# A change to a kernel

A Trainium2 kernel in Tile. Each change is traced through the code before it is run; then its result is given, and at the end why.

## The kernel

This version passes the check below. Parts that the changes do not touch are left out, as marked.

~~~python
import math
from contextlib import ExitStack
from functools import partial
import concourse.bass as bass
import concourse.tile as tile
from concourse import mybir
from concourse.masks import make_identity
from concourse._compat import with_exitstack
F32 = mybir.dt.float32
AF = mybir.ActivationFunctionType
ALU = mybir.AluOpType
AX = mybir.AxisListType
PSUM = bass.MemoryType.PSUM
DRAM = bass.MemoryType.DRAM
P = 128
D = 128
B = 2
T = 1024
NT = T // P
TB = 512
NB = T // TB
H = 16
HD = D // H
NS = 4
NG = 4
EPS = 1e-5
BIG = 3.0e38
# ... lines 28 to 32 left out
WX = 4 * I1H + 2 * D
NBLK = (B * T * K1 + E1 * (P - 1)) // P
NTT = B * NT
W = 512
NEAR = 3 * P
RAD = 128
@with_exitstack
def fused_layers_kernel(ctx: ExitStack, tc: tile.TileContext, a: dict, out: bass.AP):
    nc = tc.nc
    const = ctx.enter_context(tc.tile_pool(name="const", bufs=1))
    l1w = ctx.enter_context(tc.tile_pool(name="w1pool", bufs=1, side="right"))
    moe_pool = tc.tile_pool(name="moe", bufs=2, side="right")
    moe = moe_pool.__enter__()
    dram = ctx.enter_context(tc.tile_pool(name="dram", bufs=1, space=DRAM))
    psum = {}
    def psum_pools(n_big, n_acc, n_ffn, n_sm):
        held = ExitStack()
        for name, n in (("big", n_big), ("acc", n_acc), ("ffn", n_ffn), ("sm", n_sm)):
            if n:
                psum[name] = held.enter_context(tc.tile_pool(name=f"ps_{name}{n_sm}", bufs=n, space=PSUM))
        return held
    def big():
        return psum["big"].tile([P, 2, TB], F32, tag="big", name="big")
    def acc():
        return psum["acc"].tile([P, TB], F32, tag="acc", name="acc")
    def small():
        if "sm" not in psum:
            return big()[:, 0, :]
        return psum["sm"].tile([P, TB], F32, tag="sm", name="sm")
    def quads(t):
        return t.rearrange("p (i c) -> p i c", c=P)
    banks = psum_pools(3, 1, 1, 0)
    l0_pool = tc.tile_pool(name="l0", bufs=1)
    l0 = l0_pool.__enter__()
    def load(pool, name, shape, src=None):
        t = pool.tile(shape, F32, tag=name, name=name, bufs=1)
        nc.sync.dma_start(t, a[name] if src is None else src)
        return t
    def load_row(pool, name, n):
        return load(pool, name, [P, n], a[name].partition_broadcast(P))
    xs = [l0.tile([P, NT, D], F32, tag=f"x{b}", name=f"x{b}") for b in range(B)]
# ... lines 74 to 96 left out
    sdw = moe.tile([P, 3, D], F32, tag="sdw", name="sdw", bufs=1)
# ... lines 98 to 103 left out
    pos = const.tile([P, 2 * RAD], F32, tag="pos", name="pos")
    for m in range(H):
        nc.sync.dma_start(pos[m * HD:(m + 1) * HD, :], a["posT"])
    ident = const.tile([P, P], F32, tag="ident", name="ident")
    make_identity(nc, ident)
    mask = const.tile([P, NS], F32, tag="mask", name="mask")
    nc.vector.tensor_reduce(
        mask, ident.rearrange("p (r s d) -> p s r d", r=NG, s=NS), AX.XY, ALU.add
    )
    def sign(src, name):
        pos_ = const.tile([P, 1], F32, tag=name + "p", name=name + "p")
        neg_ = const.tile([P, 1], F32, tag=name + "n", name=name + "n")
        sg = const.tile([P, 1], F32, tag=name + "s", name=name + "s")
        nc.vector.tensor_scalar(pos_, src, 0.0, None, ALU.is_gt)
        nc.vector.tensor_scalar(neg_, src, 0.0, None, ALU.is_lt)
        nc.vector.tensor_sub(sg, pos_, neg_)
        return sg
    sq, sk, sv = sign(bvq, "sq"), sign(bvk, "sk"), sign(bvv, "sv")
    sqk = const.tile([P, 1], F32, tag="sqk", name="sqk")
    nc.vector.tensor_mul(sqk, sq, sk)
    mqk = const.tile([P, NS], F32, tag="mqk", name="mqk")
    nc.vector.tensor_scalar(mqk, mask, sqk, None, ALU.mult)
    msv = const.tile([P, NS], F32, tag="msv", name="msv")
    nc.vector.tensor_scalar(msv, mask, sv, None, ALU.mult)
    posd = const.tile([P, 2 * RAD], F32, tag="posd", name="posd")
    lo_col, hi_col = pos[:, RAD:RAD + 1], pos[:, RAD - 1:RAD]
# ... lines 130 to 132 left out
    is_aux = const.tile([P, NS], F32, tag="is_aux", name="is_aux")
    not_aux = const.tile([P, NS], F32, tag="not_aux", name="not_aux")
    pick = const.tile([P, D], F32, tag="pick", name="pick")
    for s in range(NS):
        rows = ident.rearrange("p (r c) -> p r c", r=NG)[:, :, aux[s]:aux[s] + 1]
        nc.vector.tensor_reduce(is_aux[:, s:s + 1], rows, AX.XY, ALU.add)
        nc.vector.tensor_copy(
            pick.rearrange("p (r s d) -> p r s d", r=NG, s=NS)[:, :, s, :],
            rows.to_broadcast([P, NG, HD]),
        )
    nc.vector.tensor_scalar(not_aux, is_aux, -1.0, 1.0, ALU.mult, ALU.add)
    k_add = const.tile([P, 2, NS], F32, tag="k_add", name="k_add")
    for i, col in enumerate((lo_col, hi_col)):
        nc.vector.tensor_scalar(k_add[:, i, :], not_aux, col, None, ALU.mult)
        nc.vector.tensor_add(k_add[:, i, :], k_add[:, i, :], is_aux)
    rev = const.tile([P, E0], F32, tag="rev", name="rev")
    nc.gpsimd.iota(rev, [[-1, E0]], base=E0, channel_multiplier=0,
                   allow_small_or_imprecise_dtypes=True)
    ahead = l1w.tile([P, P], F32, tag="ahead", name="ahead")
    ones = l1w.tile([P, P], F32, tag="ones", name="ones")
    nc.gpsimd.memset(ones, 1.0)
    nc.gpsimd.affine_select(out=ahead, in_=ones, pattern=[[1, P]], compare_op=ALU.is_ge, fill=0.0,
                            base=-1, channel_multiplier=-1)
    lower = l1w.tile([P, E1, E1], F32, tag="lower", name="lower")
    nc.gpsimd.memset(lower, 1.0)
    nc.gpsimd.affine_select(out=lower, in_=lower, pattern=[[1, E1], [-1, E1]], compare_op=ALU.is_ge,
                            fill=0.0, base=-1, channel_multiplier=0)
    row_no = l1w.tile([P, 1], F32, tag="row_no", name="row_no")
    nc.gpsimd.iota(row_no, [[0, 1]], base=0, channel_multiplier=1, allow_small_or_imprecise_dtypes=True)
    filled = l1w.tile([P, NTT], F32, tag="filled", name="filled")
    nc.gpsimd.iota(filled, [[P, NTT]], base=0, channel_multiplier=0, allow_small_or_imprecise_dtypes=True)
    block_no = l1w.tile([P, NBLK], F32, tag="block_no", name="block_no")
    nc.gpsimd.iota(block_no, [[1, NBLK]], base=0, channel_multiplier=0, allow_small_or_imprecise_dtypes=True)
    zeros = const.tile([P, D], F32, tag="zeros", name="zeros")
    nc.gpsimd.memset(zeros, 0.0)
    def layernorm(x, xn, pool):
        st = pool.tile([P, NT, 6], F32, tag="ln_st", name="ln_st")
        mv = pool.tile([P, NT, 2], F32, tag="ln_mv", name="ln_mv")
# ... lines 171 to 173 left out
        var = pool.tile([P, NT], F32, tag="ln_var", name="ln_var")
        root = pool.tile([P, NT], F32, tag="ln_root", name="ln_root")
        t = pool.tile([P, NT], F32, tag="ln_t", name="ln_t")
        rstd = pool.tile([P, NT], F32, tag="ln_rstd", name="ln_rstd")
# ... lines 178 to 189 left out
    def transpose_tokens(xn, xT):
        for q in range(NB):
            ps = quads(small())
            for i in range(4):
                t = 4 * q + i
                nc.tensor.transpose(ps[:, i, :], xn[:, t * D:(t + 1) * D], ident)
            dst = quads(xT[:, q * TB:(q + 1) * TB])
            if q % 2:
                nc.scalar.copy(dst, ps)
            else:
                nc.vector.tensor_copy(dst, ps)
    def spread(col, n):
        return col.unsqueeze(2).to_broadcast([P, col.shape[1], n])
    def top_k(work, n_rows, n, k, pool, tag, each=None):
        picked = None if each else pool.tile([P, n_rows, n], F32, tag=tag + "p", name=tag + "p")
        best = pool.tile([P, n_rows], F32, tag=tag + "b", name=tag + "b")
        eq = pool.tile([P, n_rows, n], F32, tag=tag + "e", name=tag + "e")
        order = rev[:, E0 - n:E0].unsqueeze(1).to_broadcast([P, n_rows, n])
        for j in range(k):
            yield
            nc.vector.tensor_reduce(best, work, AX.X, ALU.max)
            nc.vector.tensor_tensor(eq, work, spread(best, n), ALU.is_equal)
            nc.vector.tensor_tensor(eq, eq, order, ALU.mult)
            yield
            nc.vector.tensor_reduce(best, eq, AX.X, ALU.max)
            if each:
                one = each[j]
            elif j == 0:
                one = picked
            else:
                one = pool.tile([P, n_rows, n], F32, tag=tag + "o", name=tag + "o")
            nc.vector.tensor_tensor(one, eq, spread(best, n), ALU.is_equal)
            if j and not each:
                nc.vector.tensor_add(picked, picked, one)
            if j < k - 1:
                nc.vector.scalar_tensor_tensor(work, one, -BIG, work, ALU.mult, ALU.add)
        return picked
    def top_groups(sc, n, g, k, pool, tag):
        v = sc.rearrange("p t (g m) -> p (t g) m", g=g)
        names = ["hi", "lo", "hj", "lj"]
        t = {m: pool.tile([P, NT * g], F32, tag=tag + m, name=tag + m) for m in names}
        nc.vector.tensor_tensor(t["hi"], v[:, :, 0], v[:, :, 1], ALU.max)
        nc.vector.tensor_tensor(t["lo"], v[:, :, 0], v[:, :, 1], ALU.min)
        nc.vector.tensor_tensor(t["hj"], v[:, :, 2], v[:, :, 3], ALU.max)
        nc.vector.tensor_tensor(t["lj"], v[:, :, 2], v[:, :, 3], ALU.min)
        yield
        nc.vector.tensor_tensor(t["lo"], t["lo"], t["lj"], ALU.max)
        nc.vector.tensor_tensor(t["lj"], t["hi"], t["hj"], ALU.min)
        nc.vector.tensor_tensor(t["lo"], t["lo"], t["lj"], ALU.max)
        nc.vector.tensor_tensor(t["hi"], t["hi"], t["hj"], ALU.max)
        gs = pool.tile([P, NT, g], F32, tag=tag + "gs", name=tag + "gs")
        nc.vector.tensor_add(gs.rearrange("p t g -> p (t g)"), t["hi"], t["lo"])
        return (yield from top_k(gs, NT, g, k, pool, tag + "k"))
    def gate_logits(xT, w, n):
        ps = small()[:, 0:NT * n].rearrange("p (t n) -> p t n", n=n)
        for i in range(NT):
            nc.tensor.matmul(ps[:, i, :], xT[:, i * P:(i + 1) * P], w, start=True, stop=True)
        return ps
    def combine_weights_out(cw, n, pool, rows, b):
        cwT = pool.tile([n, T], F32, tag="cwT", name="cwT", bufs=2)
        for q in range(NB):
            ps = quads(small())
            for i in range(4):
                nc.tensor.transpose(ps[0:n, i, :], cw[:, 4 * q + i, :], ident)
            nc.vector.tensor_copy(quads(cwT[:, q * TB:(q + 1) * TB]), ps[0:n])
        nc.sync.dma_start(rows[:, b * T:(b + 1) * T], cwT)
        return cwT
    def keep_rows(eng, dst, y, rows, first):
        if first:
            eng.tensor_scalar(dst, y, rows, None, ALU.mult)
        else:
            eng.scalar_tensor_tensor(dst, y, rows, dst, ALU.mult, ALU.add)
    units, opened, closed = [], [], [0]
    later = []
    def ffn_block(parts, xT, tok, yT, bias_mm, out_bias):
        held = {}
        for i, part in enumerate(parts):
            units.append((part, xT, tok, held, i == 0, i == len(parts) - 1, yT, bias_mm, out_bias))
    def open_unit():
        (m, wa, wb, w2m, ba, bb, rows), xT, tok = units[len(opened)][:3]
        if rows is not None:
            cb = moe.tile([P, TB], F32, tag="cb", name="cb", bufs=3)
            for lo, hi, src in rows:
                nc.sync.dma_start(cb[lo:hi, :], src[tok:tok + TB].partition_broadcast(hi - lo))
        hh = big()
        nc.tensor.matmul(hh[0:m, 0, :], wa, xT, start=True, stop=True)
        nc.tensor.matmul(hh[0:m, 1, :], wb, xT, start=True, stop=True)
        sg = moe.tile([P, TB], F32, tag="sg", name="sg")
        t = moe.tile([P, TB], F32, tag="t", name="t")
        h = moe.tile([P, TB], F32, tag="h", name="h", bufs=4)
        if ba is None:
            nc.scalar.activation(sg[0:m], hh[0:m, 0, :], AF.Sigmoid)
            nc.vector.tensor_mul(t[0:m], hh[0:m, 0, :], sg[0:m])
            nc.vector.tensor_mul(h[0:m], hh[0:m, 1, :], t[0:m])
        else:
            nc.scalar.activation(sg[0:m], hh[0:m, 0, :], AF.Sigmoid, bias=ba)
            nc.vector.scalar_tensor_tensor(t[0:m], hh[0:m, 0, :], ba, sg[0:m], ALU.add, ALU.mult)
            nc.vector.scalar_tensor_tensor(h[0:m], hh[0:m, 1, :], bb, t[0:m], ALU.add, ALU.mult)
        if rows is not None:
            nc.gpsimd.tensor_mul(h[0:m], h[0:m], cb[0:m])
        opened.append(h)
    def close_unit():
        (m, _, _, w2m, _, _, _), _, _, held, first, last, yT, bias_mm, out_bias = units[closed[0]]
        h = opened[closed[0]]
        opened[closed[0]] = None
        closed[0] += 1
        if first:
            held["y"] = psum["ffn"].tile([P, TB], F32, tag="ffn", name="ffn")
        y = held["y"]
        nc.tensor.matmul(y, w2m, h[0:m], start=first, stop=last and bias_mm is None)
        if last:
            yT = yT()
            if bias_mm is not None:
                nc.tensor.matmul(y, bias_mm[0], bias_mm[1], start=False, stop=True)
            if out_bias is not None:
                nc.vector.tensor_scalar(yT, y, out_bias, None, ALU.add)
            else:
                nc.scalar.copy(yT, y)
    cw0_rows = dram.tile([E0, B * T], F32, tag="cw0", name="cw0")
    slots_x = dram.tile([NBLK * P, D], F32, tag="slots_x", name="slots_x")
    wx = dram.tile([E1 * P, WX], F32, tag="wx", name="wx")
    slots_y = dram.tile([NBLK * P, D], F32, tag="slots_y", name="slots_y")
    xn0, xT0, cwT0 = {}, {}, {}
    def normed0(b):
        xn0[b] = l0.tile([P, T], F32, tag=f"xn{b}", name=f"xn{b}")
        layernorm(xs[b], xn0[b], l0)
    def turned0(b):
        xT0[b] = l0.tile([P, T], F32, tag=f"xT{b}", name=f"xT{b}")
        transpose_tokens(xn0[b], xT0[b])
    def gate0(b):
        ps = gate_logits(xT0[b], gw, E0)
        sc = l0.tile([P, NT, E0], F32, tag="sc", name="sc")
        red = l0.tile([P, NT], F32, tag="red", name="red")
        work = l0.tile([P, NT, E0], F32, tag="work", name="work")
        nc.vector.tensor_tensor(sc, ps, gb.unsqueeze(1).to_broadcast([P, NT, E0]), ALU.add)
        nc.vector.tensor_reduce(red, sc, AX.X, ALU.max)
        nc.vector.tensor_tensor(sc, sc, spread(red, E0), ALU.subtract)
        nc.scalar.activation(sc, sc, AF.Exp)
        nc.vector.tensor_reduce(red, sc, AX.X, ALU.add)
        nc.vector.reciprocal(red, red)
        nc.vector.tensor_tensor(sc, sc, spread(red, E0), ALU.mult)
        keep = yield from top_groups(sc, E0, G0, KG0, l0, "g0")
        drop = l0.tile([P, NT, G0], F32, tag="drop", name="drop")
        nc.vector.tensor_scalar(drop, keep, -1.0, BIG, ALU.add, ALU.mult)
        wide = [P, NT * G0, E0 // G0]
        kw = keep.rearrange("p t g -> p (t g)").unsqueeze(2).to_broadcast(wide)
        dw = drop.rearrange("p t g -> p (t g)").unsqueeze(2).to_broadcast(wide)
        w4 = work.rearrange("p t (g m) -> p (t g) m", g=G0)
        nc.vector.tensor_tensor(w4, sc.rearrange("p t (g m) -> p (t g) m", g=G0), kw, ALU.mult)
        nc.vector.tensor_tensor(w4, w4, dw, ALU.add)
        picked = yield from top_k(work, NT, E0, K0, l0, "e0")
        nc.vector.tensor_mul(picked, picked, sc)
        yield
        cwT0[b] = combine_weights_out(picked, E0, l0, cw0_rows, b)
    def blocks0(b):
        parts = [
            (P, w1[:, m * P:(m + 1) * P], w3[:, m * P:(m + 1) * P], w2[:, m, :], b1[:, m:m + 1],
             b3[:, m:m + 1], [(0, I0, cw0_rows[2 * m]), (I0, P, cw0_rows[2 * m + 1])])
            for m in range(M0)
        ] + [(P, sw1, sw3, sw2, sb1, sb3, None)]
        def output(q):
            yT0[b, q] = moe.tile([P, TB], F32, tag="yT", name="yT")
            return yT0[b, q]
        for q in range(NB):
            ffn_block(parts, xT0[b][:, q * TB:(q + 1) * TB], b * T + q * TB, partial(output, q),
                      (b2, cwT0[b][:, q * TB:(q + 1) * TB]), sb2)
    attn0, yT0, masked, y_of, at_of = {}, {}, {}, {}, {}
    steps0 = [(b, s, q, kt) for b in range(B) for s in range(NS) for q in range(NB)
              for kt in range(4 * (q + 1))]
    def scores0(i):
        b, s, q, kt = steps0[i]
        if kt == q == 0:
            masked[b, s] = l0.tile([P, T], F32, tag="qm", name="qm", bufs=2)
            nc.vector.tensor_scalar(masked[b, s], xT0[b], mqk[:, s:s + 1], None, ALU.mult)
            if s == 0:
                attn0[b] = l0.tile([P, T], F32, tag="attn", name="attn", bufs=2)
        off = max(0, kt * P - q * TB)
        halves = [big(), big()]
        for r in (2, 3, 0, 1):
            g = slice(32 * r, 32 * r + 32)
            nc.tensor.matmul(
                halves[r // 2][:, r % 2, off:TB], xT0[b][g, kt * P:(kt + 1) * P],
                masked[b, s][g, q * TB + off:(q + 1) * TB], start=True, stop=True,
            )
        at = l0.tile([P, NG, TB], F32, tag="at", name="at", bufs=2)
# ... lines 375 to 385 left out
        b, s, q, kt = steps0[i]
# ... lines 387 to 390 left out
        y, at = y_of[b, s, q], at_of.pop(i)
# ... lines 392 to 399 left out
    def added0(b):
        for q in range(NB):
            nc.gpsimd.tensor_add(yT0[b, q], yT0[b, q], attn0[b][:, q * TB:(q + 1) * TB])
    def merged0(b):
        x2s[b] = const.tile([P, NT, D], F32, tag=f"x2{b}", name=f"x2{b}")
        for q in range(NB):
            ps = quads(small())
            for i in range(4):
                nc.tensor.transpose(ps[:, i, :], yT0[b, q][:, i * P:(i + 1) * P], ident)
            nc.vector.tensor_add(x2s[b][:, 4 * q:4 * q + 4, :], xs[b][:, 4 * q:4 * q + 4, :], ps)
        xn1[b] = const.tile([P, T], F32, tag=f"xn1{b}", name="xn1")
        layernorm(x2s[b], xn1[b], l0)
    def turned1(b):
        xT1[b] = const.tile([P, T], F32, tag=f"xT1{b}", name=f"xT1{b}")
        transpose_tokens(xn1[b], xT1[b])
    chosen = [l1w.tile([P, NTT, E1], F32, tag=f"chosen{j}", name=f"chosen{j}") for j in range(K1)]
    share = l1w.tile([P, NTT, K1], F32, tag="share", name="share")
    def gate1(b):
        ps = gate_logits(xT1[b], gate_w, E1)
        sc = l1w.tile([P, NT, E1], F32, tag="sc", name="sc1")
        sf = l1w.tile([P, NT, E1], F32, tag="sf", name="sf1")
        red = l1w.tile([P, NT], F32, tag="red", name="red1")
# ... lines 422 to 439 left out
    slot_of = l1w.tile([P, NTT, K1], U32, tag="slot_of", name="slot_of")
    weight_row = l1w.tile([P, NBLK], U32, tag="weight_row", name="weight_row")
    def sort1():
        wide = [P, NTT, E1]
        some = l1w.tile(wide, F32, tag="some", name="some")
        at = l1w.tile(wide, F32, tag="at", name="at1")
        count = l1w.tile([P, 4, E1], F32, tag="count", name="count")
        n_tok, n_blk, start_, end_ = (count[:, i, :] for i in range(4))
        slot = l1w.tile([P, NTT, K1], F32, tag="slot", name="slot")
# ... lines 449 to 453 left out
        ps = small()
# ... lines 455 to 482 left out
        row = l1w.tile([P, NBLK], F32, tag="row", name="row")
# ... lines 484 to 493 left out
    def clear(i):
        n = min(4, NBLK - 4 * i)
        nc.sync.dma_start(slots_x[4 * i * P:(4 * i + n) * P, :].rearrange("(i p) d -> p i d", p=P),
                          zeros.unsqueeze(1).to_broadcast([P, n, D]))
    def regroup(i):
        by_row = wx.rearrange("(e p) w -> p e w", p=P)
        if i < 2:
            nc.sync.dma_start(by_row[:, :, i * I1:(i + 1) * I1],
                              a[("gproj", "uproj")[i]].rearrange("p (e w) -> p e w", e=E1))
        else:
            c = slice(2 * I1 + (i - 2) * D, 2 * I1 + (i - 1) * D)
            nc.sync.dma_start(wx.rearrange("(e p) w -> e p w", p=P)[:, 0:I1H, c],
                              a["dproj"].rearrange("(e j p) d -> j e p d", j=2, p=I1H)[i - 2])
            nc.sync.dma_start(by_row[I1H:P, :, c], zeros[I1H:P].unsqueeze(1).to_broadcast([P - I1H, E1, D]))
    scatters, fetched, last_exp = [], {}, {}
    def paced(d):
        tc.add_manual_dep(d.ins, last_exp["name"], mybir.DependencyInfo(
            mybir.DependencyClass.Sync, mybir.DependencyReason.SCHED_ONLY), reason="pace")
    def scatter(i):
        t, j = i // K1, i % K1
        x = xn1[t // NT][:, (t % NT) * D:(t % NT + 1) * D]
        d = nc.gpsimd.indirect_dma_start(
            slots_x[:, :], bass.IndirectOffsetOnAxis(ap=slot_of[:, t, j:j + 1], axis=0), x, None
        )
        tc.declare_no_dep(d.ins, group="scatters", reason="every choice has a slot of its own")
        tc.add_to_no_dep_group("scatters", d.ins)
        scatters.append(d.ins.name)
        paced(d)
    def gather(i):
        t, j = i // K1, i % K1
        y = pools["late"].tile([P, D], F32, tag="got", name="got", bufs=6)
        d = nc.gpsimd.indirect_dma_start(
            y, None, slots_y[:, :], bass.IndirectOffsetOnAxis(ap=slot_of[:, t, j:j + 1], axis=0)
        )
        paced(d)
        fetched[i] = y
    def gathered(i):
        t, j = i // K1, i % K1
        x = x2s[t // NT][:, t % NT, :]
        y = fetched.pop(i)
        nc.gpsimd.tensor_scalar(y, y, share[:, t, j:j + 1], None, ALU.mult)
        nc.gpsimd.tensor_add(x, x, y)
        if t < NT and j == K1 - 1 and t % 4 == 3:
            result(0, t // 4)
    def result(b, q):
        nc.sync.dma_start(out[b, q * TB:(q + 1) * TB, :].rearrange("(i p) d -> p i d", p=P),
                          x2s[b][:, 4 * q:4 * q + 4, :])
    held = {}
    block_w, block_x, block_xT, block_h, block_y = {}, {}, {}, {}, {}
    def fetch_w(i):
        if i >= NBLK:
            return
        if i % 6 < 4:
            t = const.tile([P, T], F32, tag=("xn10", "xn11", "xT10", "xT11")[i % 6], name="blockw")
        else:
            t = held["p"][i % 2][:, 0:T]
        nc.gpsimd.indirect_dma_start(
            t[:, 0:WX], None, wx[:, :], bass.IndirectOffsetOnAxis(ap=weight_row[:, i:i + 1], axis=0)
        )
        block_w[i] = t
    def fetch_x(g):
        if 4 * g >= NBLK:
            return
        n = min(4, NBLK - 4 * g)
        t = quads(held["p"][0][:, T + TB * (g % 2):T + TB * (g % 2 + 1)])
        d = nc.sync.dma_start(
            t[:, 0:n, :], slots_x[4 * g * P:(4 * g + n) * P, :].rearrange("(i p) d -> p i d", p=P)
        )
        for name in scatters:
            tc.add_manual_dep(d.ins, name, mybir.DependencyInfo(
                mybir.DependencyClass.Sync, mybir.DependencyReason.DATA), reason="any slot")
        block_x[g] = t
    def turn_x(g):
        if 4 * g >= NBLK:
            return
        n = min(4, NBLK - 4 * g)
        ps = quads(small())
        x = block_x.pop(g)
        for i in range(n):
            nc.tensor.transpose(ps[:, i, :], x[:, i, :], ident)
        t = quads(held["p"][1][:, T + TB * (g % 2):T + TB * (g % 2 + 1)])
        nc.scalar.copy(t[:, 0:n, :], ps[:, 0:n, :])
        block_xT[g] = t
    def hidden(i):
        w, xT = block_w[i], block_xT[i // 4][:, i % 4, :]
        ps = quads(small())[0:I1H]
        for j in range(4):
            nc.tensor.matmul(ps[:, j, :], w[:, j * I1H:(j + 1) * I1H], xT, start=True, stop=True)
        sg = w[0:I1H, WX:WX + 2 * P].rearrange("p (i c) -> p i c", c=P)
        h = pools["late"].tile([P, 2, P], F32, tag="bh", name="bh", bufs=3)[0:I1H]
        nc.scalar.activation(sg, ps[:, 0:2, :], AF.Sigmoid)
        nc.vector.tensor_mul(sg, ps[:, 0:2, :], sg)
        nc.vector.tensor_mul(h, ps[:, 2:4, :], sg)
        block_h[i] = h
    def outputs(i):
        g, n = i // 4, min(4, NBLK - i // 4 * 4)
        if i % 4 == 0:
            block_y[g] = quads(small())
        ps, h, w = block_y[g], block_h.pop(i), block_w.pop(i)
        for j in range(2):
            c = 4 * I1H + j * D
            nc.tensor.matmul(ps[:, i % 4, :], h[:, j, :], w[0:I1H, c:c + D], start=(j == 0), stop=(j == 1))
        if i % 4 == n - 1:
            t = quads(pools["late"].tile([P, TB], F32, tag="yu", name="by"))
            nc.scalar.copy(t[:, 0:n, :], ps[:, 0:n, :])
            nc.sync.dma_start(
                slots_y[4 * g * P:(4 * g + n) * P, :].rearrange("(i p) d -> p i d", p=P), t[:, 0:n, :]
            )
    def experts():
        held["p"] = [pools["late"].tile([P, NG * TB], F32, tag="p", name="room", bufs=2) for _ in range(2)]
        for i in range(4, 6):
            fetch_w(i)
        for g in range(2):
            fetch_x(g)
        turn_x(0)
        for i in range(NBLK + 2):
            if i < NBLK:
                hidden(i)
            if i >= 2:
                outputs(i - 2)
                fetch_w(i + 4)
            if i % 4 == 1:
                turn_x(i // 4 + 1)
                fetch_x(i // 4 + 2)
    yT1 = {}
    def folded1(b, q):
        ps = quads(small())
        for i in range(4):
            nc.tensor.transpose(ps[:, i, :], yT1[b, q][:, i * P:(i + 1) * P], ident)
        x = x2s[b][:, 4 * q:4 * q + 4, :]
        nc.vector.tensor_add(x, x, ps)
    def blocks1(b):
        parts = []
        for m in range(3):
            n = min(P, SH1 - m * P)
            parts.append((n, sgw[:, m * P:m * P + n], suw[:, m * P:m * P + n], sdw[0:n, m, :], None, None, None))
        def output(q):
            yT1[b, q] = moe.tile([P, TB], F32, tag="yT", name="yT")
            later.append([2, folded1, (b, q)])
            return yT1[b, q]
        for q in range(NB):
            ffn_block(parts, xT1[b][:, q * TB:(q + 1) * TB], b * T + q * TB, partial(output, q), None, None)
    groups = [(b, s, q) for b in range(B) for s in range(NS) for q in range(NB)]
    LEAD = 10
    full, head, near, qa, negmax, yacc, probs = {}, {}, {}, {}, {}, {}, {}
    attn = {}
    pools = {}
    N_BOUNCE = 10
    bounces = []
    def opened1():
        pools["l1"] = ctx.enter_context(tc.tile_pool(name="l1", bufs=1))
        for s in range(NS):
            for i in range(4):
                t = pools["l1"].tile([P, D], F32, tag=f"negmax{s}{i}", name=f"negmax{s}{i}")
                nc.gpsimd.memset(t, 0.0)
                negmax[s, i] = t
    def bounce_rows(i):
        t = dram.tile([NG, P, W], F32, tag=f"bounce{i}", name=f"bounce{i}")
        for r in range(NG):
            nc.sync.dma_start(t[r, :, 0:P - 1], zeros[:, 0:P - 1])
        bounces.append(t)
    def four_banks():
        if "sm" in psum:
            return [small() for _ in range(NG)]
        pairs = [big(), big()]
        return [pairs[r // 2][:, r % 2, :] for r in range(NG)]
    def rows_of(r):
        return slice(32 * r, 32 * r + 32)
    def projections(b):
        l1 = pools["l1"]
        qf = l1.tile([P, T], F32, tag="qf", name="qf")
        kf = l1.tile([P, T], F32, tag="kf", name="kf")
        v = l1.tile([P, NT, D], F32, tag="vf", name="vf")
        for q in range(NB):
            c = slice(q * TB, (q + 1) * TB)
            ps = small()
            nc.tensor.matmul(ps, wq, xT1[b][:, c], start=True, stop=True)
            nc.scalar.mul(qf[:, c], ps, 1.0 / math.sqrt(HD))
            ps = small()
            nc.tensor.matmul(ps, wk, xT1[b][:, c], start=True, stop=True)
            nc.vector.tensor_copy(kf[:, c], ps)
            ps = quads(small())
            for i in range(4):
                t = q * TB + i * P
                nc.tensor.matmul(ps[:, i, :], xT1[b][:, t:t + P], wv, start=True, stop=True)
            nc.scalar.copy(v[:, 4 * q:4 * q + 4, :], ps)
        full[b] = qf, kf, v
    def operands(b, s):
        l1 = pools["l1"]
        qf, kf, v = full[b]
        qs = l1.tile([P, T], F32, tag="qs", name="qs", bufs=2)
        nc.vector.tensor_scalar(qs, qf, mask[:, s:s + 1], None, ALU.mult)
        ks = []
        for i, name in enumerate(("kls", "khs")):
            t = l1.tile([P, T], F32, tag=name, name=name, bufs=2)
            nc.vector.tensor_scalar(t, kf, not_aux[:, s:s + 1], k_add[:, i, s:s + 1], ALU.mult, ALU.add)
            ks.append(t)
        vs = l1.tile([P, NT, D], F32, tag="vs", name="vs", bufs=2)
        nc.gpsimd.tensor_copy(vs, v)
        ones = vs.rearrange("p t (r c) -> p t r c", r=NG)[:, :, :, aux[s]:aux[s] + 1]
        nc.gpsimd.memset(ones, 1.0)
        head[b, s] = qs, ks[0], ks[1], vs
    n_rel = [0]
    def positions(n, pair):
        b, s, q = groups[n]
        l1 = pools["l1"]
        qs = head[b, s][0]
        ps = [t.rearrange("p (j w) -> p j w", j=2) for t in four_banks()]
        for j in range(2):
            t = q * TB + (2 * pair + j) * P
            for r in range(NG):
                g = rows_of(r)
                nc.tensor.matmul(ps[r][:, j, :], qs[g, t:t + P], posd[g, :], start=True, stop=True)
        rel = l1.tile([P, 2 * NG * NEAR], F32, tag="rel", name="rel")
        rel = rel.rearrange("p (j r w) -> p j r w", j=2, r=NG)
        for r in range(NG):
            nc.scalar.copy(rel[:, :, r, 0:2 * RAD], ps[r])
        for j in range(2):
            nc.vector.tensor_copy(
                rel[:, j, :, 2 * RAD:NEAR],
                rel[:, j, :, 2 * RAD - 1:2 * RAD].to_broadcast([P, NG, NEAR - 2 * RAD]),
            )
        for j in range(2):
            bounce = bounces[n_rel[0] % N_BOUNCE]
            n_rel[0] += 1
            nc.sync.dma_start(
                bounce[:, :, P - 1:P - 1 + NEAR].rearrange("r p w -> p r w"), rel[:, j, :, :]
            )
            slot = (4 * n + 2 * pair + j) % 10
            t = pools["l1" if slot < 6 else "late"].tile([P, NG, NEAR], F32, tag=f"near{slot}", name="near")
            skew = bass.AP(bounce.tensor, bounce.offset + P - 1, [[W - 1, P], [P * W, NG], [1, NEAR]])
            nc.sync.dma_start(t, skew)
            near[n, 2 * pair + j] = t
    def spans(lo, hi, cut):
        c = min(max(lo, cut), hi)
        return [(lo, c, 0)] * (lo < c) + [(c, hi, 1)] * (c < hi)
    maxima = {}
    def scan(n, i, half):
        b, s, q = groups[n]
        l1 = pools["l1"]
        qs, kl, kh, _ = head[b, s]
        qt = 4 * q + i
        ps = four_banks()
        lo, hi = 4 * half, 4 * half + 4
        for k0, k1, far in spans(lo, hi, qt + 2):
            for r in range(NG):
                g = rows_of(r)
                nc.tensor.matmul(
                    ps[r][:, (k0 - lo) * P:(k1 - lo) * P], qs[g, qt * P:(qt + 1) * P],
                    (kh if far else kl)[g, k0 * P:k1 * P], start=True, stop=True,
                )
        if half == 0:
            maxima[n, i] = l1.tile([P, NG, 4], F32, tag="maxima", name="maxima", bufs=3), []
        mx, used = maxima[n, i]
        n0, n1 = max(lo, qt - 1), min(hi, qt + 2)
        if n0 >= n1:
            pieces = [(lo, hi, False)]
        else:
            pieces = [(lo, n0, False)] * (lo < n0) + [(n0, n1, True)] + [(n1, hi, False)] * (n1 < hi)
        for k0, k1, close in pieces:
            slot = len(used)
            used.append(slot)
            for r in range(NG):
                part = ps[r][:, (k0 - lo) * P:(k1 - lo) * P]
                if close:
                    junk = l1.tile([P, NEAR], F32, tag="junk", name="junk")
                    w0 = (k0 - (qt - 1)) * P
                    nc.vector.tensor_tensor_reduce(
                        junk[:, 0:(k1 - k0) * P], part, near[n, i][:, r, w0:w0 + (k1 - k0) * P],
                        1.0, -BIG, ALU.add, ALU.max, mx[:, r, slot:slot + 1],
                    )
                else:
                    nc.vector.tensor_reduce(mx[:, r, slot:slot + 1], part, AX.X, ALU.max)
        if half == 1:
            out_ = negmax[s, i].rearrange("p (r c) -> p r c", r=NG)[:, :, aux[s]]
            nc.vector.tensor_reduce(out_, mx[:, :, 0:len(used)], AX.X, ALU.max, negate=True)
    def augment(n):
        b, s, q = groups[n]
        ps = small()
        for i in range(4):
            nc.tensor.matmul(
                ps[:, i * P:(i + 1) * P], negmax[s, i], ident, is_transpose=True, start=True, stop=True
            )
        t = pools["l1"].tile([P, TB], F32, tag="qa", name="qa", bufs=2)
        nc.vector.tensor_add(t, head[b, s][0][:, q * TB:(q + 1) * TB], ps)
        qa[n] = t
    def scores(n, kt):
        b, s, q = groups[n]
        _, kl, kh, _ = head[b, s]
        ps = [small() for _ in range(NG)]
        close = [i for i in range(4) if abs(4 * q + i - kt) <= 1]
        for r in range(NG):
            for i in close:
                w0 = (kt - (4 * q + i) + 1) * P
                nc.tensor.matmul(
                    ps[r][:, i * P:(i + 1) * P], near[n, i][:, r, w0:w0 + P], ident,
                    is_transpose=True, start=(i == close[0]), stop=False, skip_group_check=True,
                )
        cut = min(max(kt - 1 - 4 * q, 0), 4)
        parts = [(0, cut, kh)] * (cut > 0) + [(cut, 4, kl)] * (cut < 4)
        for m, (i0, i1, k) in enumerate(parts):
            for r in range(NG):
                g = rows_of(r)
                nc.tensor.matmul(
                    ps[r][:, i0 * P:i1 * P], k[g, kt * P:(kt + 1) * P], qa[n][g, i0 * P:i1 * P],
                    start=(m == 0 and not close), stop=(m == len(parts) - 1), skip_group_check=True,
                )
        p = pools["late"].tile([P, NG * TB], F32, tag="p", name="p", bufs=2)
        p = p.rearrange("p (r c) -> p r c", r=NG)
        for r in range(NG):
            e = nc.scalar.activation(p[:, r, :], ps[r], AF.Exp)
        last_exp["name"] = e.ins.name
        probs[n, kt] = p
    def values(n, kt, part):
        b, s, q = groups[n]
        vs = head[b, s][3]
        if kt == 0:
            yacc[n] = acc()
        y = yacc[n]
        for r in range(NG):
            nc.tensor.matmul(
                y[rows_of(r), part], vs[:, kt, rows_of(r)], probs[n, kt][:, r, part],
                start=(kt == 0), stop=(kt == NT - 1 and part.stop == TB),
            )
    def unload(n):
        b, s, q = groups[n]
        late = pools["late"]
        if s == q == 0:
            attn[b] = [late.tile([P, T], F32, tag=name, name=name) for name in ("attn1", "sums")]
        yu = late.tile([P, TB], F32, tag="yu", name="yu")
        nc.scalar.copy(yu, yacc[n])
        for dst, rows in zip(attn[b], (mask, is_aux)):
            keep_rows(nc.vector, dst[:, q * TB:(q + 1) * TB], yu, rows[:, s:s + 1], s == 0)
    def finish(b, q):
        y, sums = attn[b]
        for i in range(4):
            c = slice(q * TB + i * P, q * TB + (i + 1) * P)
            ps = small()
            nc.tensor.matmul(ps[:, 0:P], pick, sums[:, c], start=True, stop=True)
            inv = pools["late"].tile([P, P], F32, tag="inv", name="inv", bufs=2)
            nc.vector.reciprocal(inv, ps[:, 0:P])
            nc.vector.tensor_mul(y[:, c], y[:, c], inv)
    def project(b, q):
        y = attn[b][0]
        ps = quads(small())
        for i in range(4):
            c = slice(q * TB + i * P, q * TB + (i + 1) * P)
            nc.tensor.matmul(ps[:, i, :], y[:, c], wp, start=True, stop=True)
        x = x2s[b][:, 4 * q:4 * q + 4, :]
        nc.vector.tensor_add(x, x, ps)
        if b:
            result(b, q)
    begin = {}
    def at_step(t, f, *args):
        begin.setdefault(t, []).append((f, args))
    for n, (b, s, q) in enumerate(groups):
        t0 = 8 * n - LEAD
        if q == 0:
            if s == 0:
                at_step(t0 - 8, projections, b)
            at_step(t0 - 7, operands, b, s)
        for pair in range(2):
            at_step(0 if (n, pair) == (1, 1) else 8 * n - 13 + 4 * pair, positions, n, pair)
    for n, (b, s, q) in enumerate(groups):
        for m in range(8):
            if 8 * n - LEAD + m < 0:
                at_step(8 * n - LEAD + m, scan, n, m // 2, m % 2)
    at_step(-2, augment, 0)
    gates = {}
    def begin_gate(key, gen):
        gates[key] = gen
        next(gen)
    def go_on(key, last=False):
        for _ in gates[key]:
            if not last:
                return
    N_ATT, U0, HALF = len(steps0), 13, NB * (M0 + 1)
    N_PARTS0, N_PARTS1 = 15, 12
    extra = {}
    def at(c, f, *args):
        extra.setdefault(c, []).append((f, args))
    at(0, normed0, 0)
    at(0, turned0, 0)
# ... lines 877 to 887 left out
    at(26, blocks0, 1)
    m0 = U0 + HALF + 3
    at(m0, added0, 0)
    at(m0 + 1, merged0, 0)
    at(m0 + 5, turned1, 0)
    at(m0 + 6, begin_gate, (1, 0), gate1(0))
    for i in range(N_PARTS1):
        at(m0 + 7 + i, go_on, (1, 0))
    at(m0 + 9 + N_PARTS1, go_on, (1, 0), True)
    for i in range(N_BOUNCE):
        at(30 + i, bounce_rows, i)
    for i in range(-(-NBLK // 4)):
        at(30 + N_BOUNCE + i, clear, i)
    for i in range(4):
        at(60 + 4 * i, regroup, i)
    at(N_ATT, blocks1, 0)
    at(N_ATT + 2, added0, 1)
    at(N_ATT + 4, merged0, 1)
    at(N_ATT + 5, lambda: l0_pool.__exit__(None, None, None))
    at(N_ATT + 5, opened1)
    at(N_ATT + 9, turned1, 1)
    at(N_ATT + 9, blocks1, 1)
    LAST = N_ATT + 22
    for t in sorted(begin):
        if t < 0:
            for f, args in begin[t]:
                at(LAST + t * (LAST - N_ATT - 6) // -min(begin), f, *args)
    with tc.manual_schedule(engines={mybir.EngineType.PE}):
        c = 0
        while c < LAST or closed[0] < len(units):
            for f, args in extra.get(c, ()):
                f(*args)
            if c < N_ATT:
                scores0(c)
                due = max(0, c - U0 + 1)
                if due > HALF:
                    due = HALF + (due - HALF) * HALF // (N_ATT - U0 - HALF)
            else:
                due = len(units)
            fresh = len(opened) < due
            if fresh:
                open_unit()
            if 0 < c <= N_ATT:
                values0(c - 1)
            if closed[0] < len(opened) - 2 or (not fresh and c >= N_ATT and closed[0] < len(opened)):
                close_unit()
            for entry in list(later):
# ... lines 935 to 938 left out
            c += 1
        for _, f, args in later:
            f(*args)
    moe_pool.__exit__(None, None, None)
    banks.close()
    banks = psum_pools(0, 1, 0, 7)
    ctx.callback(banks.close)
    pools["late"] = ctx.enter_context(tc.tile_pool(name="late", bufs=1, side="right"))
    N_STEPS = 8 * len(groups)
    left, right, whole = slice(0, TB // 2), slice(TB // 2, TB), slice(0, TB)
    def is_near(t):
        if t >= N_STEPS:
            return False
        q = groups[t // 8][2]
        return any(abs(4 * q + i - t % 8) <= 1 for i in range(4))
    SORT, SCATTER, EXPERTS = 1, 26, 8 * len(groups) // B
    aside = {}
    def beside(t, f, *args):
        aside.setdefault(t, []).append((f, args))
    def routing():
        yield from gate1(1)
        yield from sort1()
    route = routing()
    def route_on(last=False):
        for _ in route:
            if not last:
                return
    for t in range(SORT, SCATTER - 1):
        for i in range(1 + t % 2):
            beside(t, route_on)
    beside(SCATTER - 1, route_on, True)
    for i in range(NTT * K1):
        beside(SCATTER + i // 2, scatter, i)
        beside(EXPERTS + 1 + 3 * i // 4, gather, i)
        beside(EXPERTS + 4 + 3 * i // 4, gathered, i)
    for i in range(4):
        beside(EXPERTS - 1, fetch_w, i)
    with tc.manual_schedule(engines={mybir.EngineType.PE}):
        for t in range(N_STEPS + 1):
            if t == EXPERTS:
                values(t // 8 - 1, NT - 1, whole)
                experts()
            before = begin.get(t, ())
            for f, args in before:
                if f is not positions:
                    f(*args)
            if t < N_STEPS:
                scores(t // 8, t % 8)
            n, kt = (t - 1) // 8, (t - 1) % 8
            halved = 0 < kt and t + 1 < N_STEPS and not is_near(t + 1) and not before
            if t and t != EXPERTS:
                values(n, kt, left if halved else whole)
            m = t + LEAD
            if m < N_STEPS:
                scan(m // 8, m % 8 // 2, m % 2)
            if halved:
                values(n, kt, right)
            for f, args in before:
                if f is positions:
                    f(*args)
            if (t + 2) % 8 == 0 and t + 2 < N_STEPS:
                augment((t + 2) // 8)
            for f, args in aside.get(t, ()):
                f(*args)
            n, k = (t - 9) // 8, (t - 9) % 8
            if t >= 9 and k == 0:
                unload(n)
            b, s, q = groups[min(max(n, 0), len(groups) - 1)]
            if t >= 9 and s == NS - 1 and n < len(groups):
                if k == 2:
                    finish(b, q)
                if k == 4:
                    project(b, q)
        unload(len(groups) - 1)
        finish(*groups[-1][::2])
        project(*groups[-1][::2])
def kernel(**inputs):
    import numpy as np
# ... lines 1017 to 1053 left out
    nc = bacc.Bacc("TRN2", target_bir_lowering=False, num_devices=1)
    arrays, args = {}, {}
    for name, v in laid.items():
        v = np.ascontiguousarray(v)
        arrays[f"in_{name}_dram"] = v
        args[name] = nc.dram_tensor(
            f"in_{name}_dram", v.shape, mybir.dt.from_np(v.dtype), kind="ExternalInput"
        ).ap()
    out = nc.dram_tensor("out_0_dram", (B, T, D), F32, kind="ExternalOutput").ap()
    with tile.TileContext(nc) as tc:
        fused_layers_kernel(tc, args, out)
    r = run_bass_kernel_spmd(nc, [arrays], core_ids=[0])
    return r.results[0]["out_0_dram"]
~~~

## The check

Each version is built for the chip and then run in the instruction-level simulator with its race detector on. The run must end, and the outputs must be finite and agree with the reference within bounds. A version can fail by a data race, a semaphore race, a deadlock, NaN or inf, wrong values, a read of memory that it has not written, or a refusal by the build. The simulator fills memory that was never written with NaN and refuses most reads of bytes that still belong to an earlier tile. Tile gives a tile its slot at its first write; tiles of one tag take their slots in the order in which the code first writes them, while other ready work may be reordered; a deadlock over slots is found when the kernel is built.

## Change 1, to the kernel above

~~~diff
--- before.py
+++ after.py
@@ -62,6 +62,7 @@
     def quads(t):
         return t.rearrange("p (i c) -> p i c", c=P)
     banks = psum_pools(3, 1, 1, 0)
+    early = ctx.enter_context(tc.tile_pool(name="early", bufs=1))
     l0_pool = tc.tile_pool(name="l0", bufs=1)
     l0 = l0_pool.__enter__()
     def load(pool, name, shape, src=None):
@@ -279,8 +280,9 @@
         h = moe.tile([P, TB], F32, tag="h", name="h", bufs=4)
         if ba is None:
             nc.scalar.activation(sg[0:m], hh[0:m, 0, :], AF.Sigmoid)
-            nc.vector.tensor_mul(t[0:m], hh[0:m, 0, :], sg[0:m])
-            nc.vector.tensor_mul(h[0:m], hh[0:m, 1, :], t[0:m])
+            nc.scalar.copy(t[0:m], hh[0:m, 1, :])
+            nc.vector.tensor_mul(sg[0:m], hh[0:m, 0, :], sg[0:m])
+            nc.gpsimd.tensor_mul(h[0:m], t[0:m], sg[0:m])
         else:
             nc.scalar.activation(sg[0:m], hh[0:m, 0, :], AF.Sigmoid, bias=ba)
             nc.vector.scalar_tensor_tensor(t[0:m], hh[0:m, 0, :], ba, sg[0:m], ALU.add, ALU.mult)
@@ -660,10 +662,9 @@
     def rows_of(r):
         return slice(32 * r, 32 * r + 32)
     def projections(b):
-        l1 = pools["l1"]
-        qf = l1.tile([P, T], F32, tag="qf", name="qf")
-        kf = l1.tile([P, T], F32, tag="kf", name="kf")
-        v = l1.tile([P, NT, D], F32, tag="vf", name="vf")
+        qf = early.tile([P, T], F32, tag="qf", name="qf")
+        kf = early.tile([P, T], F32, tag="kf", name="kf")
+        v = early.tile([P, NT, D], F32, tag="vf", name="vf")
         for q in range(NB):
             c = slice(q * TB, (q + 1) * TB)
             ps = small()
@@ -671,32 +672,33 @@
             nc.scalar.mul(qf[:, c], ps, 1.0 / math.sqrt(HD))
             ps = small()
             nc.tensor.matmul(ps, wk, xT1[b][:, c], start=True, stop=True)
-            nc.vector.tensor_copy(kf[:, c], ps)
+            nc.scalar.copy(kf[:, c], ps)
             ps = quads(small())
             for i in range(4):
                 t = q * TB + i * P
                 nc.tensor.matmul(ps[:, i, :], xT1[b][:, t:t + P], wv, start=True, stop=True)
             nc.scalar.copy(v[:, 4 * q:4 * q + 4, :], ps)
         full[b] = qf, kf, v
+    def queries(b, s):
+        qs = early.tile([P, T], F32, tag="qs", name="qs", bufs=2)
+        nc.vector.tensor_scalar(qs, full[b][0], mask[:, s:s + 1], None, ALU.mult)
+        head[b, s] = (qs,)
     def operands(b, s):
         l1 = pools["l1"]
-        qf, kf, v = full[b]
-        qs = l1.tile([P, T], F32, tag="qs", name="qs", bufs=2)
-        nc.vector.tensor_scalar(qs, qf, mask[:, s:s + 1], None, ALU.mult)
+        _, kf, v = full[b]
         ks = []
         for i, name in enumerate(("kls", "khs")):
             t = l1.tile([P, T], F32, tag=name, name=name, bufs=2)
-            nc.vector.tensor_scalar(t, kf, not_aux[:, s:s + 1], k_add[:, i, s:s + 1], ALU.mult, ALU.add)
+            nc.gpsimd.tensor_scalar(t, kf, not_aux[:, s:s + 1], k_add[:, i, s:s + 1], ALU.mult, ALU.add)
             ks.append(t)
         vs = l1.tile([P, NT, D], F32, tag="vs", name="vs", bufs=2)
         nc.gpsimd.tensor_copy(vs, v)
         ones = vs.rearrange("p t (r c) -> p t r c", r=NG)[:, :, :, aux[s]:aux[s] + 1]
         nc.gpsimd.memset(ones, 1.0)
-        head[b, s] = qs, ks[0], ks[1], vs
-    n_rel = [0]
-    def positions(n, pair):
+        head[b, s] += (*ks, vs)
+    n_rel, bounce_of = [0], {}
+    def by_position(n, pair):
         b, s, q = groups[n]
-        l1 = pools["l1"]
         qs = head[b, s][0]
         ps = [t.rearrange("p (j w) -> p j w", j=2) for t in four_banks()]
         for j in range(2):
@@ -704,7 +706,7 @@
             for r in range(NG):
                 g = rows_of(r)
                 nc.tensor.matmul(ps[r][:, j, :], qs[g, t:t + P], posd[g, :], start=True, stop=True)
-        rel = l1.tile([P, 2 * NG * NEAR], F32, tag="rel", name="rel")
+        rel = early.tile([P, 2 * NG * NEAR], F32, tag="rel", name="rel")
         rel = rel.rearrange("p (j r w) -> p j r w", j=2, r=NG)
         for r in range(NG):
             nc.scalar.copy(rel[:, :, r, 0:2 * RAD], ps[r])
@@ -714,16 +716,22 @@
                 rel[:, j, :, 2 * RAD - 1:2 * RAD].to_broadcast([P, NG, NEAR - 2 * RAD]),
             )
         for j in range(2):
-            bounce = bounces[n_rel[0] % N_BOUNCE]
+            bounce = bounce_of[n, pair, j] = bounces[n_rel[0] % N_BOUNCE]
             n_rel[0] += 1
             nc.sync.dma_start(
                 bounce[:, :, P - 1:P - 1 + NEAR].rearrange("r p w -> p r w"), rel[:, j, :, :]
             )
+    def near_by(n, pair):
+        for j in range(2):
+            bounce = bounce_of.pop((n, pair, j))
             slot = (4 * n + 2 * pair + j) % 10
             t = pools["l1" if slot < 6 else "late"].tile([P, NG, NEAR], F32, tag=f"near{slot}", name="near")
             skew = bass.AP(bounce.tensor, bounce.offset + P - 1, [[W - 1, P], [P * W, NG], [1, NEAR]])
             nc.sync.dma_start(t, skew)
             near[n, 2 * pair + j] = t
+    def positions(n, pair):
+        by_position(n, pair)
+        near_by(n, pair)
     def spans(lo, hi, cut):
         c = min(max(lo, cut), hi)
         return [(lo, c, 0)] * (lo < c) + [(c, hi, 1)] * (c < hi)
@@ -851,14 +859,10 @@
         if q == 0:
             if s == 0:
                 at_step(t0 - 8, projections, b)
+            at_step(t0 - 7, queries, b, s)
             at_step(t0 - 7, operands, b, s)
         for pair in range(2):
-            at_step(0 if (n, pair) == (1, 1) else 8 * n - 13 + 4 * pair, positions, n, pair)
-    for n, (b, s, q) in enumerate(groups):
-        for m in range(8):
-            if 8 * n - LEAD + m < 0:
-                at_step(8 * n - LEAD + m, scan, n, m // 2, m % 2)
-    at_step(-2, augment, 0)
+            at_step(8 * n - 13 + 4 * pair, positions, n, pair)
     gates = {}
     def begin_gate(key, gen):
         gates[key] = gen
@@ -901,17 +905,28 @@
     for i in range(4):
         at(60 + 4 * i, regroup, i)
     at(N_ATT, blocks1, 0)
+    at(N_ATT, projections, 0)
+    at(N_ATT, queries, 0, 0)
+    at(N_ATT + 1, by_position, 0, 0)
     at(N_ATT + 2, added0, 1)
+    at(N_ATT + 2, by_position, 0, 1)
     at(N_ATT + 4, merged0, 1)
     at(N_ATT + 5, lambda: l0_pool.__exit__(None, None, None))
     at(N_ATT + 5, opened1)
-    at(N_ATT + 9, turned1, 1)
+    for pair in range(2):
+        at(N_ATT + 5, near_by, 0, pair)
+    at(N_ATT + 5, operands, 0, 0)
+    at(N_ATT + 5, by_position, 1, 0)
+    at(N_ATT + 6, near_by, 1, 0)
+    at(N_ATT + 8, turned1, 1)
     at(N_ATT + 9, blocks1, 1)
-    LAST = N_ATT + 22
-    for t in sorted(begin):
-        if t < 0:
-            for f, args in begin[t]:
-                at(LAST + t * (LAST - N_ATT - 6) // -min(begin), f, *args)
+    for m in range(LEAD):
+        at(N_ATT + 7 + m, scan, m // 8, m % 8 // 2, m % 2)
+    at(N_ATT + 9, by_position, 1, 1)
+    at(N_ATT + 12, queries, 0, 1)
+    at(N_ATT + 12, operands, 0, 1)
+    LAST = N_ATT + 7 + LEAD
+    at(LAST - 1, augment, 0)
     with tc.manual_schedule(engines={mybir.EngineType.PE}):
         c = 0
         while c < LAST or closed[0] < len(units):
@@ -923,7 +938,8 @@
                 if due > HALF:
                     due = HALF + (due - HALF) * HALF // (N_ATT - U0 - HALF)
             else:
-                due = len(units)
+                due = 2 * HALF + (min(max(c - N_ATT - 1, 0), 2) if c < N_ATT + 7 else c - N_ATT - 4)
+            due = min(due, len(units))
             fresh = len(opened) < due
             if fresh:
                 open_unit()
@@ -951,7 +967,7 @@
             return False
         q = groups[t // 8][2]
         return any(abs(4 * q + i - t % 8) <= 1 for i in range(4))
-    SORT, SCATTER, EXPERTS = 1, 26, 8 * len(groups) // B
+    SORT, SCATTER, EXPERTS = 1, 33, 8 * len(groups) // B + 3
     aside = {}
     def beside(t, f, *args):
         aside.setdefault(t, []).append((f, args))
@@ -964,7 +980,7 @@
             if not last:
                 return
     for t in range(SORT, SCATTER - 1):
-        for i in range(1 + t % 2):
+        for i in range(1 + (t % 4 == 0)):
             beside(t, route_on)
     beside(SCATTER - 1, route_on, True)
     for i in range(NTT * K1):
@@ -974,9 +990,10 @@
     for i in range(4):
         beside(EXPERTS - 1, fetch_w, i)
     with tc.manual_schedule(engines={mybir.EngineType.PE}):
+        near_by(1, 1)
         for t in range(N_STEPS + 1):
             if t == EXPERTS:
-                values(t // 8 - 1, NT - 1, whole)
+                values((t - 1) // 8, (t - 1) % 8, whole)
                 experts()
             before = begin.get(t, ())
             for f, args in before:
@@ -985,7 +1002,7 @@
             if t < N_STEPS:
                 scores(t // 8, t % 8)
             n, kt = (t - 1) // 8, (t - 1) % 8
-            halved = 0 < kt and t + 1 < N_STEPS and not is_near(t + 1) and not before
+            halved = 0 < kt and t != EXPERTS and t + 1 < N_STEPS and not is_near(t + 1) and not before
             if t and t != EXPERTS:
                 values(n, kt, left if halved else whole)
             m = t + LEAD
~~~

### Trace

**Step 1. Hunks in order.**
- A pool `early` (left side, bufs 1) opens before `l0`.
- The bias-free branch of `open_unit`: `t` becomes a scalar copy of `hh[:,1]`, `sg` is multiplied in place, and `h` is made on gpsimd.
- `qf`, `kf`, `vf`, `qs` and `rel` move from `l1` to `early`; the `kf` copy moves to scalar.
- `operands` splits off `queries`; its key tiles move to gpsimd.
- `positions` splits into `by_position` (write bounce) and `near_by` (read bounce).
- The negative steps of `begin` are replaced by explicit `at(...)` calls; LAST becomes N_ATT+17.
- `due` is repaced after N_ATT.
- SCATTER is 33, EXPERTS is 67, and route pacing changes.
- `near_by(1, 1)` opens the second loop; `values` at EXPERTS and `halved` are adjusted.

**Step 2. Pool nesting and space.** `early` enters `ctx` before `l0` opens, and `l0_pool.__exit__` at N_ATT+5 pops the newer pool; `l1` is stacked later. The order is last in, first out. `early` takes 4+4+4 KiB, two `qs` of 4 KiB and `rel` of 2·4·384·4 = 12 KiB, so 32 KiB. In the late phase these bytes merely moved out of `l1`. In the first loop they are new beside `l0`. Printed `l0` tiles (x, xn, xT, qm, attn, at, cwT) come to about 64 KiB; its hidden weights prevent an exact total. The late phase carries `late` (over 55 KiB) and the rest of `l1`, both absent while `l0` is open. An overflow is not shown, but stays a residue.

**Step 3. `open_unit`.** Does gpsimd touch PSUM? `nc.gpsimd.tensor_mul(h[0:m], t[0:m], sg[0:m])` has three SBUF operands; the reads of `hh` are on scalar and vector. `t` is written over `[0:m]` before it is read. The in-place `sg` multiply has identical input and output patterns and one PSUM input. Legal.

**Step 4. Gpsimd key tiles.** `nc.gpsimd.tensor_scalar(t, kf, not_aux[...], k_add[...])` reads SBUF only, with both scalars F32. For (0,2), begun at t=15, the slot of `kls` is held until `scores(15)`, and that of `vs` until values at t=16. Could this close a cycle? The work of t=15 and 16 needs vector, scalar and PE results from group 1, not the new head; the first scan of group 4 is at t=22. No cycle.

**Step 5. Names before reads in the first loop.** N_ATT is 2·4·(4+8) = 96. At 96, `projections(0)` fills `full[0]` and `queries(0,0)` sets `head[0,0]`. At 97 and 98, `by_position(0,0)` and `(0,1)` use bounces 0,1 and 2,3, made at c=30 to 39. `small()` and `four_banks()` use `big` here, as "sm" does not exist; two of three slots at most are requested per call, each drained by scalar or vector. At 101: exit of `l0`, `opened1`, `near_by(0,*)` into near0 to near3, `operands(0,0)`, then `by_position(1,0)` with bounces 4,5. At 102, `near_by(1,0)` fills near4, near5 in `l1`. At 105, `by_position(1,1)` uses bounces 6,7. Its slots 6 and 7 are in `late`, which opens only after the loop, and `near_by(1, 1)` stands behind that opening. `bounce_of.pop` finds each key once. At 108 come `queries(0,1)` and `operands(0,1)`, whose `begin` entry at -1 is never executed. From t=3, `positions(2,0)` continues with bounces 8,9, and (2,1) at t=7 takes 0,1 again, long after their `near_by`.

**Step 6. Scans and augment.** `at(N_ATT + 7 + m, scan, ...)` for m=0..9 runs at 103 to 112; `at(LAST - 1, augment, 0)` is also at 112 and is appended later. So does scan m=9 disturb it? m=9 is `scan(1, 0, 1)`, half 1, and writes `negmax[s, i]` = `negmax[0, 0]`, since group 1 also has s=0. `augment(0)` then reads `negmax[0,0]` holding the maximum of query tile 4 instead of tile 0. Formerly augment stood at step -2, beside m=8 (half 0), before that write. This is a real change in a value.

**Step 7. Effect of that value.** `augment` adds it to the auxiliary row of `qa`, where `k_add` makes the key 1, so each score of a query is shifted by one constant. `values` makes numerator and sum from the same `probs`, the ones column of `vs` giving the sum, and `finish` divides. A common factor exp(shift) cancels. Only an overflow near exp(88), or underflow of a whole row, would break it. The shift is the difference between two queries' maxima over the same keys, for layer-normalised tokens with HD = 8 and a 1/sqrt(HD) scale; such a gap is likely modest, though the weights' scale is not printed. `augment(1)` at t=6 still finds group 1's value in `negmax[0,0]`, and group 2's scan writes only at t=7, under s=1. So finite and equal up to rounding, on ordinary inputs.

**Step 8. `due` and unit order.** M0 is not printed; with M0 = 16, HALF = 34 and 68 layer-0 units are opened by c=95, with 66 closed. c=96 and 97 have due 68, not fresh, so units 66 and 67 close; `added0(1)` at 98 finds `yT0[1,1]`. At 98 and 99 due is 69 and 70, held until 102; units 68 and 69 close at 100 and 101. At 103 due is 71, rising by one per trip to 80 at 112. Unit 70 closes at 105, when `yT1[0,0]` takes a `yT` slot, after `merged0(1)` at 100 read it. `turned1(1)` at 104 precedes `blocks1(1)` at 105. The loop runs on until every unit is closed; at most three `h` of four are live.

**Step 9. EXPERTS = 67.** At t=67 the early call is `values(8, 2, whole)`, the very call skipped by `t != EXPERTS`; `halved` is false there, so no right half repeats. Both `p` slots are consumed before `experts()` takes them, and `scores` follows. `yacc[8]` stays in its own `acc` bank while experts use `sm`. `unload(7)` at 65 has finished with `yu` in program order; `finish(0,1)` and `project(0,1)` at 67 and 69 read `attn[0]` before `unload(8)` at 73.

**Step 10. Scatter and gather.** K1 is not printed; with 4, scatters run t=33 to 64, before `fetch_w` at 66 overwrites the `xn1` and `xT1` tags and before `fetch_x` names them. `projections(1)`, at 46, has read `xT1[1]`. Gathers end at 115, `gathered` at 118, before `project(1,0)` and its `result` at 125. Result (0,0) at 82 and (0,1) at 94 follow their projects. Route pacing gives 38 advances, then the drain at t=32. `sort1` is partly left out, but its order is unchanged.

**Step 11. Weighing.** The riskiest new access is the overwrite of `negmax[0,0]` before `augment(0)`; `keep_rows` with `mask` and `is_aux`, then the division in `finish`, cancel it. Next is the unknown space beside `l0`. No unordered access or cycle was met, so a pass is forecast, with wrong values or a space refusal as the remaining hazards.

Verdict before the run: it passes the check (chance of passing: 77 in 100).

### Result

The version produced NaN or inf.

~~~text
NonfiniteError: dt.float32@sm_3720_set:[[512, 128], [1, 512]]_acted has 8 nonfinite elements, 0.01220703125%
~~~

## Trying a fix

Step 6 found it, and the harmless ending of Step 7 fails: the 8 nonfinite elements in a [128, 512] `sm` activation fit `AF.Exp` overflowing on tile 4's maximum. `augment(0)` must follow scan m=7 and precede m=9, as the old step -2 did.

~~~diff
--- before.py
+++ after.py
@@ -927,5 +927,5 @@
     at(N_ATT + 12, operands, 0, 1)
     LAST = N_ATT + 7 + LEAD
-    at(LAST - 1, augment, 0)
+    at(LAST - 2, augment, 0)
     with tc.manual_schedule(engines={mybir.EngineType.PE}):
         c = 0
~~~

`augment(0)` now runs at 111, after scan m=7 at 110 and beside m=8, whose half 0 writes no `negmax`; m=9 follows at 112. The augment reads tile 0's own maximum, so the exponents stay bounded. It asks for one `big` slot after the two of the scan, all drained by vector work, and needs no new space. The later order around the experts, hidden behind this stop, is the remaining risk. Chance of passing: 90 in 100.

The patched version passed the check.

The pass confirms that the nonfinite elements go away once `augment(0)` reads tile 0's own maxima; which instruction raised the message was inferred, and the patched version was not run on a chip. The patch cures the fault and adds no wait beyond the order that the read needs. It gives up no part of the change: every move between engines and pools stays.

## Why change 1 failed

The rule comes from the code: it keeps `AF.Exp` finite by shifting each row by its own maximum, and nothing printed bounds the exponent under another row's maximum. `negmax` is indexed by s and tile only, so where group n+1 has the same s as group n, `augment(n)` must precede half 1 of group n+1's tile 0. Before the change, the entry at step -2 stood one step before that scan and protected the read.

The same holds on a chip (not run): Tile orders these accesses by the code, so the wrong maximum is used there as well.

The trace in hindsight. Step 6 found the overwrite exactly; step 7 dismissed it: "such a gap is likely modest, though the weights' scale is not printed", and "So finite and equal up to rounding, on ordinary inputs." The cancellation in `finish` holds only while every Exp stays finite. The bound on the gap between two queries' maxima was assumed, although the step itself named overflow near exp(88) as the exception.

The printed code argued against the assumption. `scan` takes an exact maximum per query and head and `augment` spends matmuls on applying it, which is the guard against overflow. The second loop keeps the safe order: `augment((t + 2) // 8)` runs at t = 8k - 2, where `scan` has reached only half 0 of the next group's tile 0. Breaking that order once at the seam should have weighed as a fault. The size of the gap depends on inputs that are not printed, so overflow was a strong risk, not a calculable certainty. Step 11 repeated the error by saying that `keep_rows` and the division "cancel it". The patched version passed with that one call moved, so the space beside `l0`, the other worry of step 11, was no fault.

To carry over. When a rescheduled softmax reuses a per-row maximum buffer across groups, check that each read precedes the next group's write. Do not excuse a stale maximum by normalisation unless the printed code bounds the exponent.
